# A change to a kernel

A Trainium2 kernel in raw Bass. Each change is traced through the code before it is run; then its result is given, and at the end why.

## The inputs

From the reference program:

~~~python
kernel_name = 'mk_early_fusion_embed_d4_tok_img1024_r4_740cde'
~~~

The reference program's inputs, by name, type and shape:

~~~text
x: float32 [4, 3, 96, 96]
x_txt: int32 [4, 512]
L0_tok_W: float32 [256, 768]
L0_tok_b: float32 [256]
L0_tok_cls_token: float32 [1, 1, 256]
L0_tok_pos_embedding: float32 [1, 37, 256]
L0_txt_emb: float32 [8000, 256]
L0_txt_in_proj_w: float32 [768, 256]
L0_txt_in_proj_b: float32 [768]
L0_txt_out_proj_w: float32 [256, 256]
L0_txt_out_proj_b: float32 [256]
L0_txt_w1: float32 [1024, 256]
L0_txt_b1: float32 [1024]
L0_txt_w2: float32 [256, 1024]
L0_txt_b2: float32 [256]
L0_txt_g1: float32 [256]
L0_txt_beta1: float32 [256]
L0_txt_g2: float32 [256]
L0_txt_beta2: float32 [256]
L0_attn_Wq: float32 [256, 256]
L0_attn_Wk: float32 [256, 256]
L0_attn_Wv: float32 [256, 256]
L0_attn_Wbeta: float32 [16, 256]
L0_attn_bbeta: float32 [16]
L0_attn_Wmix: float32 [16, 256]
L0_attn_bmix: float32 [16]
L0_attn_Wgate: float32 [8, 256]
L0_attn_bgate: float32 [8]
L0_attn_Wout: float32 [256, 256]
L0_attn_bout: float32 [256]
L0_attn_ln_g: float32 [256]
L0_attn_ln_b: float32 [256]
L0_ffn_index_b: int32 [512]
L0_ffn_index_t: int32 [512]
L0_ffn_sw1: float32 [128, 256]
L0_ffn_sb1: float32 [128]
L0_ffn_sw2: float32 [128, 256]
L0_ffn_sb2: float32 [128]
L0_ffn_sw3: float32 [256, 128]
L0_ffn_sb3: float32 [256]
L0_ffn_s_ln_g: float32 [128]
L0_ffn_s_ln_b: float32 [128]
L0_ffn_sg_w: float32 [1, 256]
L0_ffn_sg_b: float32 [1]
L0_ffn_eg_w: float32 [8, 256]
L0_ffn_eg_b: float32 [8]
L0_ffn_exp_bias: float32 [8]
L0_ffn_ew1: float32 [8, 128, 256]
L0_ffn_eb1: float32 [8, 128]
L0_ffn_ew2: float32 [8, 128, 256]
L0_ffn_eb2: float32 [8, 128]
L0_ffn_ew3: float32 [8, 256, 128]
L0_ffn_eb3: float32 [8, 256]
L0_ffn_sel_ln_g: float32 [128]
L0_ffn_sel_ln_b: float32 [128]
L1_attn_W_in: float32 [256, 1024]
L1_attn_b_in: float32 [1024]
L1_attn_conv_w: float32 [512, 1, 3]
L1_attn_conv_b: float32 [512]
L1_attn_Wa: float32 [512, 512]
L1_attn_ba: float32 [512]
L1_attn_Wb: float32 [512, 512]
L1_attn_bb: float32 [512]
L1_attn_Wc: float32 [512, 512]
L1_attn_bc: float32 [512]
L1_attn_Wo: float32 [512, 256]
L1_attn_bo: float32 [256]
L1_attn_gamma: float32 [256]
L1_attn_beta: float32 [256]
L1_ffn_W_gate_router: float32 [256, 8]
L1_ffn_expert_bias: float32 [8]
L1_ffn_Wg: float32 [8, 256, 192]
L1_ffn_Wu: float32 [8, 256, 192]
L1_ffn_Wd: float32 [8, 192, 256]
L1_ffn_Wg_s: float32 [256, 192]
L1_ffn_Wu_s: float32 [256, 192]
L1_ffn_Wd_s: float32 [192, 256]
L2_attn_Wk: float32 [256, 32]
L2_attn_Wv: float32 [256, 32]
L2_attn_Wq: float32 [8, 256, 32]
L2_attn_Wp: float32 [256, 256]
L2_attn_bp: float32 [256]
L2_ffn_weight: float32 [256, 256]
L2_ffn_aux_weight1: float32 [256, 256]
L2_ffn_aux_weight2: float32 [256, 256]
L2_ffn_bias: float32 [256]
L3_attn_g_norm: float32 [256]
L3_attn_w_qkv: float32 [256, 768]
L3_attn_b_qkv: float32 [768]
L3_attn_w_proj: float32 [256, 256]
L3_attn_b_proj: float32 [256]
L3_ffn_Ws: float32 [256, 8]
L3_ffn_bs: float32 [8]
L3_ffn_Wg: float32 [8, 256, 688]
L3_ffn_Wu: float32 [8, 256, 688]
L3_ffn_Wd: float32 [8, 688, 256]
~~~

## The kernel

This version passes the check below. Parts that the changes do not touch are left out, as marked.

~~~python
from contextlib import ExitStack
import concourse.bass as bass
from concourse import mybir
F32 = mybir.dt.float32
F32R = mybir.dt.float32r
I32 = mybir.dt.int32
U32 = mybir.dt.uint32
ALU = mybir.AluOpType
ACT = mybir.ActivationFunctionType
AX_X = mybir.AxisListType.X
P = 128
D = 256
KD = D // P
NB = 4
S_IMG = 37
S_TXT = 512
S = S_IMG + S_TXT
NT = NB * S
CH = 6
CN = NT // CH
RT = 18
RN = NT // RT
NE = 8
LANES = ((0, RN // 16 * 16), (RN // 16 * 16, RN))
BLOCKS = (2 * NT + NE * (P - 1)) // P
# ... lines 26 to 30 left out
class Chain:
    def __init__(self, engine, semaphore):
        self.engine, self.semaphore = engine, semaphore
        self.base, self.n, self.turn = 0, 0, None
# ... lines 35 to 38 left out
        self.base, self.n, self.turn = self.base + turns * self.per, 0, None
    def value(self):
        return self.base + self.n if self.turn is None else self.turn * self.per + (self.base + self.n)
    def step(self, instruction):
        self.n += 1
        instruction.then_inc(self.semaphore, 1)
        self.engine.wait_ge(self.semaphore, self.value())
class Scope:
    def __init__(self, nc, ctx, name):
        self.nc, self.ctx, self.name = nc, ctx, name
    def sb(self, name, shape, dt=F32):
        return self.ctx.enter_context(self.nc.sbuf_tensor(f"{self.name}_{name}", shape, dt))
    def ps(self, name, shape):
        return self.ctx.enter_context(self.nc.psum_tensor(f"{self.name}_{name}", shape, F32))
    def sem(self, name):
        handle = self.nc.alloc_semaphore(f"{self.name}_{name}")
        Scope.in_use.append(handle)
        return handle
# ... lines 57 to 61 left out
def chunk(t, k, i):
    return t[:, k, bass.ds(i * CN, CN)]
def both(t, i):
    return t[:, :, bass.ds(i * CN, CN)]
def bank(ps, i, rows=P, n=CN):
    return ps[0:rows, bass.ds(i, 1), 0:n].rearrange("p a n -> p (a n)")
# ... lines 68 to 83 stand in the diff
        self.sq_summed = sc.sem(tag + "_sq_summed")
# ... lines 85 to 171 stand in the diff
        self.nc, self.dram = nc, dram
        self.h = sc.sb("h", [P, KD, NT])
# ... lines 174 to 181 stand in the diff
        sc = Scope(nc, ctx, "cst")
        landed = sc.sem("landed")
        block = ctx.enter_context(nc.Block())
        @block.sync
        def _(sp):
            sp.dma_start(g.ident[:], g.dram["c_ident"]).then_inc(landed, 16)
            sp.wait_ge(landed, 16)
# ... lines 189 to 196 stand in the diff
    tb = top[:].rearrange("p (t a) -> p t a", a=1).to_broadcast(full)
    chain.step(nc.vector.tensor_tensor(ranked[:], scores, tb, ALU.is_ge))
    rb = rank[0:full[0], :].rearrange("p (a e) -> p a e", a=1).to_broadcast(full)
    chain.step(nc.vector.tensor_tensor(ranked[:], ranked[:], rb, ALU.mult))
    chain.step(nc.vector.tensor_reduce(top_rank[:], ranked[:], AX_X, ALU.max))
    kb = top_rank[:].rearrange("p (t a) -> p t a", a=1).to_broadcast(full)
# ... lines 203 to 205 left out
class Routes:
    def __init__(self, sc):
        self.slot = sc.sb("slot", [P, BLOCKS], I32)
        self.token = sc.sb("token", [P, BLOCKS], I32)
        self.gate = sc.sb("gate", [P, BLOCKS])
        self.need = sc.sb("need", [P, BLOCKS], I32)
def mixture(g, tag, w_name, F, kind, w_router, b_router, shared=None, out=None):
    nc, dram = g.nc, g.dram
    NF, FO, FT = hidden_tiles(F)
    FW = max(FT)
    W = 2 * KD * F + NF * D
# ... lines 217 to 223 left out
    X_BANK, Y_BANK, L_BANK, S_BANK = 5, 6, 7, 2
    RING, X_RING = 4, 8
    with ExitStack() as ctx:
        sc = Scope(nc, ctx, tag)
        routes = Routes(sc)
        w = sc.sb("w", [P, NX, W])
        ps = sc.ps("ps", [P, 8, 512])
# ... lines 231 to 240 left out
        bias = sc.sb("bias", [P, NE])
# ... lines 242 to 252 left out
        ones = sc.sb("ones", [P, NE])
# ... lines 254 to 262 left out
        low = sc.sb("low", [RN, 2 * RT])
# ... lines 264 to 270 left out
        value = sc.sb("value", [P, BLOCKS])
# ... lines 272 to 279 left out
        rstd = sc.sb("rstd", [RN, RT])
        nbias = sc.sb("nbias", [RN, RT])
        if shared:
            rows = sc.sb("rows", [RN, RT, D])
            base = sc.sb("base", [RN, RT, D])
            u_sb = sc.sb("u_sb", [P, 2, F])
            second = sc.sb("second", [RN, RT, D])
# ... lines 287 to 290 left out
        else:
# ... lines 292 to 297 left out
            second = w[0:RN, 2:4, :].rearrange("p e f -> p (e f)")[:, 0:RT * D].rearrange("p (t d) -> p t d", d=D)
        xg = [sc.sb(f"xg{b}", [P, D]) for b in range(X_RING)]
# ... lines 300 to 304 left out
        landed = sc.sem("landed")
# ... lines 306 to 312 left out
        std_ready = sc.sem("std_ready")
# ... lines 314 to 345 left out
        added = sc.sem("added")
# ... lines 347 to 401 left out
        def _(pe):
# ... lines 403 to 501 left out
            def down(q):
                n = size(q)
                if dense(q):
                    pe.wait_ge(ht_shared, q + 1)
                    of = w[:, NE, 2 * KD * F:W]
                else:
                    pe.wait_ge(ht_ready, (q - n_shared + 1) * NH)
                    of = w[:, bass.ds(number[q % 4] - 1, 1), 2 * KD * F:W].rearrange("p o f -> p (o f)")
# ... lines 510 to 549 left out
        def _(pool):
# ... lines 551 to 558 left out
            def fetch(j):
                after(pool, xt_turned, n_shared + j - X_RING + 1 if j >= X_RING else 0)
                nc.gpsimd.indirect_dma_start(xg[j % X_RING][:], None, dram["s_rows"], bass.IndirectOffsetOnAxis(
# ... lines 562 to 571 left out
            for j in range(BLOCKS):
# ... lines 573 to 577 left out
                nc.gpsimd.indirect_dma_start(dram["s_y"], bass.IndirectOffsetOnAxis(
                    ap=routes.slot[:, j:j + 1], axis=0), y[j % RING][:], None).then_inc(y_stored[j % RING], 16)
            for i, (lo, hi) in enumerate(tails):
# ... lines 581 to 584 left out
                else:
                    pool.wait_ge(second_landed[i], 32)
                    nc.gpsimd.tensor_tensor(second[:, lo:hi, :], second[:, lo:hi, :], first[:, lo:hi, :],
                                            ALU.add).then_inc(half_sum, 1)
        @block.scalar
        def _(act):
            def deviations(i):
# ... lines 592 to 598 stand in the diff
                if not shared:
                    after(act, row_stored[i % 5], 32 * (i // 5))
                for t in range(lo, hi):
                    nc.scalar.activation(rows[:, t if shared else t % 15, :], ps[0:RN, t % 6, 0:D], ACT.Identity,
                                         bias=nbias[:, t:t + 1], scale=rstd[:, t:t + 1]).then_inc(rows_ready, 1)
# ... lines 604 to 645 left out
            def copy_y(q):
# ... lines 647 to 649 left out
                else:
# ... lines 651 to 654 left out
                    nc.scalar.activation(y[j % RING][:], ps[:, Y_BANK, 0:D], ACT.Copy,
                                         scale=routes.gate[:, j:j + 1]).then_inc(y_copied, 1)
# ... lines 657 to 668 left out
            for i, (lo, hi) in enumerate(tails):
                for a, b in LANES:
                    nc.scalar.dma_start(second[a:b, lo:hi, :], s_second[a:b, lo:hi, :]).then_inc(second_landed[i], 16)
        @block.vector
        def _(dve):
# ... lines 674 to 690 left out
            def reciprocals(i):
                lo, hi = groups[i]
                dve.wait_ge(std_ready, i + 1)
# ... lines 694 to 703 left out
            raw = ps[0:RN, L_BANK, 0:RT * NE].rearrange("p (t e) -> p t e", e=NE)
            by_token = rstd[:].rearrange("p (t a) -> p t a", a=1).to_broadcast([RN, RT, NE])
            eb = bias[0:RN, :].rearrange("p (a e) -> p a e", a=1).to_broadcast([RN, RT, NE])
            if kind == "L1":
                v.tensor_tensor(lg[:], raw, by_token, ALU.mult).then_inc(act_in, 1)
# ... lines 709 to 843 left out
def biased_experts(g, tag, x, out_t, first_e, N, chunks, width, gated):
    nc, dram = g.nc, g.dram
    H = P
    CH, CN, NT = chunks, width, chunks * width
    def chunk(t, k, i):
        return t[:, k, bass.ds(i * CN, CN)]
    def both(t, i):
        return t[:, :, bass.ds(i * CN, CN)]
    with ExitStack() as ctx:
        sc = Scope(nc, ctx, tag)
# ... lines 854 to 856 left out
        vec = [sc.sb(f"vec{b}", [P, 6]) for b in range(2)]
# ... lines 858 to 861 left out
        sq = sc.sb("sq", [P, NT])
        rstd = sc.sb("rstd", [P, NT])
# ... lines 864 to 875 left out
        mean_ready = sc.sem("mean_ready")
        centred = sc.sem("centred")
        squared = sc.sem("squared")
        var_ready = sc.sem("var_ready")
        eps_added = sc.sem("eps_added")
        recip_done = sc.sem("recip_done")
        rstd_ready = sc.sem("rstd_ready")
# ... lines 883 to 961 left out
        def _(act):
            def up(e, b, visit):
                with nc.scalar.Fori(0, CH // 2) as cc:
                    act.wait_ge(w_landed[b], (visit + 1) * n_loads)
                    for j in range(2):
                        act.wait_ge(a_ready, e * CH + cc * 2 + (j + 1))
                        nc.scalar.activation(act_a[:, j, :], ps_a[j][:, 0:CN], ACT.Silu,
                                             bias=vec[b][:, 0:1]).then_inc(silu_done, 1)
                    for j in range(2):
                        act.wait_ge(centred, e * CH + cc * 2 + (j + 1))
                        at = bass.ds((cc * 2 + j) * CN, CN)
                        nc.scalar.activation(sq[:, at], hid[b][:, at], ACT.Square).then_inc(squared, 1)
            def var(e, b, visit):
                act.wait_ge(recip_done, e + 1)
                nc.scalar.activation(rstd[:], rstd[:], ACT.Sqrt).then_inc(rstd_ready, 1)
            def out(e, b, visit):
                act.wait_ge(z_scaled, e + 1)
                nc.scalar.activation(z[:], z[:], ACT.Identity, scale=vec[b][:, 2:3],
                                     bias=vec[b][:, 3:4]).then_inc(z_ready, 1)
            schedule(nc.scalar, up, out, var)
        @block.gpsimd
        def _(pool):
            def var(e, b, visit):
                pool.wait_ge(w_landed[b], (visit + 1) * n_loads)
                pool.wait_ge(rstd_ready, e + 1)
                nc.gpsimd.tensor_tensor(z[:], hid[b][:], rstd[:], ALU.mult).then_inc(z_scaled, 1)
            schedule(nc.gpsimd, lambda *a: None, lambda *a: None, var)
        @block.vector
        def _(dve):
# ... lines 991 to 995 left out
            def up(e, b, visit):
                with nc.vector.Fori(0, CH // 2) as cc:
                    dve.wait_ge(w_landed[b], (visit + 1) * n_loads)
                    for j in range(2):
                        dve.wait_ge(silu_done, e * CH + cc * 2 + (j + 1))
                        dve.wait_ge(b_ready, e * CH + cc * 2 + (j + 1))
# ... lines 1002 to 1004 left out
                    for j in range(2):
                        dve.wait_ge(mean_ready, e * CH + cc * 2 + (j + 1))
                        at = hid[b][:, bass.ds((cc * 2 + j) * CN, CN)]
                        nc.vector.tensor_tensor(at, at, ps_m[j][:, 0:CN], ALU.subtract).then_inc(centred, 1)
            def out(e, b, visit):
                with nc.vector.Fori(0, CH) as c:
                    dve.wait_ge(y_ready, e * CH + c + 1)
                    dve.wait_ge(h_added, e * CH + c + 1)
                    for m in range(KD):
                        p, bias = ps_y[:, m, 0:CN], vec[b][:, 4 + m:5 + m]
# ... lines 1015 to 1020 left out
                    dve.wait_ge(y_used, e * CH + c + 2)
                    nc.vector.tensor_tensor(both(out_t, c), both(out_t, c), part[:], ALU.add).then_inc(h_added, 1)
            def var(e, b, visit):
                with nc.vector.Fori(0, CH // 2) as cc:
                    for j in range(2):
                        dve.wait_ge(var_ready, e * CH + cc * 2 + (j + 1))
                        nc.vector.tensor_scalar(rstd[:, bass.ds((cc * 2 + j) * CN, CN)], ps_m[j][:, 0:CN],
                                                1.0e-5, None, ALU.add).then_inc(eps_added, 1)
                dve.wait_ge(eps_added, e * CH + (CH + 2))
                nc.vector.reciprocal(rstd[:], rstd[:]).then_inc(recip_done, 1)
# ... lines 1031 to 1033 left out
        sc = Scope(g.nc, ctx, "f0")
# ... lines 1035 to 1042 left out
def select(g, xs, ys, row):
    nc, dram = g.nc, g.dram
    with ExitStack() as ctx:
        sc = Scope(nc, ctx, "f0r")
        w = sc.sb("w", [P, KD, NE + 1])
        bias = sc.sb("bias", [P, NE + 1])
# ... lines 1049 to 1064 left out
        top = sc.sb("top", [P, SEL_T])
# ... lines 1066 to 1069 left out
        ps = sc.ps("ps", [P, 8, 512])
        landed = sc.sem("landed")
# ... lines 1072 to 1079 left out
        logits = sc.sem("logits")
        act_in = sc.sem("act_in")
        act_done = sc.sem("act_done")
        gates = sc.sem("gates")
        gates_turned = sc.sem("gates_turned")
# ... lines 1085 to 1091 stand in the diff
                 (bias[:], dram["f0_router_b"].to_broadcast([P, NE + 1])),
                 (ebias[:], dram["L0_ffn_exp_bias"].to_broadcast([P, NE])), (rank[:], dram["c_rank"])]
        @block.sync
        def _(sp):
            for a, b in loads:
# ... lines 1097 to 1111 left out
        def _(pe):
            ln.tensor(nc, pe)
            pe.wait_ge(ln.normed, CH)
            pe.wait_ge(ln.std_ready, CH)
            for t in range(RT):
                if t >= 3:
                    pe.wait_ge(rows_copied, t - 2)
                for k in range(KD):
                    mm = nc.tensor.transpose(ps[0:RN, t % 3, k * P:(k + 1) * P],
                                             g.xn[:, k, t * RN:(t + 1) * RN], g.ident[:])
# ... lines 1122 to 1128 left out
            pe.wait_ge(landed, 16 * len(loads))
# ... lines 1130 to 1160 left out
        def _(dve):
# ... lines 1162 to 1164 left out
            dve.wait_ge(landed, 16 * len(loads))
# ... lines 1166 to 1194 left out
            v.tensor_tensor(ex[:], top[:], lg[:, :, NE:NE + 1].rearrange("p t a -> p (t a)"),
                            ALU.subtract).then_inc(act_in, 1)
# ... lines 1197 to 1204 left out
    nc, dram = g.nc, g.dram
    with ExitStack() as ctx:
        sc = Scope(nc, ctx, "f0w")
        rows = sc.sb("rows", [P, SEL_T, D])
        ps = sc.ps("ps", [P, SEL_T, 512])
# ... lines 1210 to 1231 left out
def add_extra(g):
    nc, dram = g.nc, g.dram
    TB = 512 // RN
    groups = [(t, min(t + TB, RT)) for t in range(0, RT, TB)]
    with ExitStack() as ctx:
        sc = Scope(nc, ctx, "f0x")
        rows = sc.sb("rows", [RN, RT, D])
        ps = sc.ps("ps", [P, 8, 512])
        landed = sc.sem("landed")
        turned = sc.sem("turned")
        added = sc.sem("added")
# ... lines 1243 to 1249 left out
        def _(pe):
            pe.wait_ge(landed, 32)
            for i, (lo, hi) in enumerate(groups):
                if i >= 4:
                    pe.wait_ge(added, (i - 3) * KD)
                for t in range(lo, hi):
                    for k in range(KD):
                        mm = nc.tensor.transpose(ps[:, i % 4 * KD + k, (t - lo) * RN:(t - lo + 1) * RN],
                                                 rows[:, t, k * P:(k + 1) * P], g.ident[0:RN, 0:RN])
                mm.then_inc(turned, 1)
        @block.vector
        def _(dve):
            for i, (lo, hi) in enumerate(groups):
                dve.wait_ge(turned, i + 1)
# ... lines 1264 to 1279 stand in the diff
            for dst, s in loads:
                sp.dma_start(dst, s).then_inc(landed, 16)
            if weights is not None and 0 in which:
                weights.sync(sp)
            if loads:
                sp.wait_ge(landed, 16 * len(loads))
        @block.tensor
        def _(pe):
# ... lines 1288 to 1294 stand in the diff
        def _(act):
            ln.scalar(nc, act)
            if weights is not None:
# ... lines 1298 to 1310 stand in the diff
        self.w_in = [sc.sb(f"w_in{n}", [P, KD, 1024], F32R) for n in range(2)]
        self.abc = [sc.sb(f"abc{n}", [P, 3, 4, 512], F32R) for n in range(2)]
        self.raw_in = early.sb("raw_in", [P, KD, 1024])
        self.raw = early.sb("raw", [P, 3, 4, 512])
        self.landed = [early.sem(f"raw_landed{n}") for n in range(4)]
        self.high = [early.sem(f"high{n}") for n in range(4)]
    def tensors(self, n):
        if n == 0:
            return self.raw_in[:], self.w_in[0][:], self.w_in[1][:]
        return self.raw[:, n - 1], self.abc[0][:, n - 1], self.abc[1][:, n - 1]
    def sync(self, sp):
        for n, name in enumerate(("W_in", "Wa", "Wb", "Wc")):
            sp.dma_start(self.tensors(n)[0], self.g.dram["L1_attn_" + name]).then_inc(self.landed[n], 16)
    def scalar(self, act, which):
        for n in which:
            raw, high, _ = self.tensors(n)
# ... lines 1327 to 1336 stand in the diff
    KI = I // P
    with ExitStack() as ctx:
        sc = Scope(nc, ctx, "s1")
        wo = sc.sb("wo", [P, KI, D])
        vec = sc.sb("vec", [P, 28])
        b_in, conv_b = vec[:, 0:8], vec[:, 8:12]
        b_abc = [vec[:, 12 + 4 * n:16 + 4 * n] for n in range(3)]
        bo, norm_g, norm_b = (sc.sb(n, [P, KD]) for n in ("bo", "norm_g", "norm_b"))
        conv_w = sc.sb("conv_w", [P, KI, 3])
        xg = sc.sb("xg", [P, KD, NT])
        with ExitStack() as mid:
            w = ScanWeights(g, sc, Scope(nc, mid, "s1m"))
# ... lines 1349 to 1356 stand in the diff
    N = 276
    W = 2 * N
    ring, takes = {}, {}
    for b in range(NB + 2):
# ... lines 1361 to 1371 left out
    for kinds in (("p", "g", "a", "b", "c"), ("out",)):
        mine = [key for key in keys if key[0] in kinds]
        for n, key in enumerate(mine):
            takes[key] = n + 1
    with ExitStack() as ctx:
        sc = Scope(nc, ctx, "sb")
# ... lines 1378 to 1383 left out
        ps = sc.ps("ps", [P, 4, 2, 512])
# ... lines 1385 to 1462 left out
        def _(act):
            ac = nc.scalar
            def upper_x(b):
                if b >= 2:
                    act.wait_ge(filled, ring["g", b - 2, KI - 1] + 1)
                ac.copy(xh[:, b % 2, :, 0:S], tokens(xg, b)).then_inc(xh_done, 1)
# ... lines 1469 to 1614 left out
def three_matrices(g):
    nc, dram = g.nc, g.dram
    with ExitStack() as ctx:
        sc = Scope(nc, ctx, "t2")
        w = sc.sb("w", [P, 3, KD, D])
        bias = sc.sb("bias", [P, KD])
# ... lines 1621 to 1625 left out
        ps = [sc.ps(f"ps{j}", [P, KD, 512]) for j in range(2)]
        ready = sc.sem("ready")
        moved = sc.sem("moved")
        added = sc.sem("added")
        block = ctx.enter_context(nc.Block())
        src, dst = (g.xn, x1, x2), (x1, x2, x3)
        @block.tensor
        def _(pe):
            for n in range(3):
                with nc.tensor.Fori(0, CH // 2) as cc:
                    for j in range(2):
                        pe.wait_ge(moved, cc * 2 + (n * CH + j + 1))
# ... lines 1638 to 1644 left out
        def _(act):
            nc.scalar.copy(x3[:, 0, 0:1], g.ident[:, 0:1]).then_inc(moved, 2)
            for n in range(3):
                with nc.scalar.Fori(0, CH // 2) as cc:
                    for j in range(2):
                        act.wait_ge(ready, cc * 2 + (n * CH + j + 1))
                        if n < 2:
                            last = nc.scalar.copy(both(dst[n], cc * 2 + j), ps[j][:, :, 0:CN])
                        else:
                            for m in range(KD):
                                last = nc.scalar.activation(chunk(x3, m, cc * 2 + j), ps[j][:, m, 0:CN], ACT.Tanh,
                                                            bias=bias[:, m:m + 1])
                        last.then_inc(moved, 1)
        @block.vector
        def _(dve):
            with nc.vector.Fori(0, CH) as i:
                dve.wait_ge(moved, i + (2 * CH + 3))
                nc.vector.tensor_tensor(both(g.h, i), both(g.h, i), both(x3, i), ALU.add).then_inc(added, 1)
class QueryWeights:
    LOADS = 9
    def __init__(self, g, sc, early):
        self.g = g
        self.wq = sc.sb("wq", [P, KD, 4, P])
        self.wk = sc.sb("wk", [P, KD, P])
        self.wv = sc.sb("wv", [P, KD, 64])
        self.wo = sc.sb("wo", [P, KD, D])
        self.bo = sc.sb("bo", [P, KD])
        self.rows = sc.sb("rows", [P, 4])
        self.den = sc.sb("den", [P, 4, 32])
        self.spread = sc.sb("spread", [P, 4, 4, P], F32R)
        self.ident = sc.sb("ident_r", [P, P], F32R)
        self.mask_q = sc.sb("mask_q", [P, P], F32R)
        self.mask_k = sc.sb("mask_k", [P, P], F32R)
        self.mask_w = sc.sb("mask_w", [P, P + 2], F32R)
        self.landed_r = sc.sem("landed_r")
        self.raw_q = early.sb("raw_q", [P, KD, D])
        self.raw_k = early.sb("raw_k", [P, KD, P])
        self.pairs = early.sb("pairs", [P, 4, 16])
        self.junk = early.sb("junk", [P, 2, 64])
        self.landed = early.sem("w_landed")
        self.zeroed = early.sem("zeroed")
        self.rows_done = early.sem("rows_done")
# ... lines 1687 to 1698 left out
    def gpsimd(self, pool, which):
        po = self.g.nc.gpsimd
        po.memset(self.mask_w[:].bitcast(F32), 0.0).then_inc(self.zeroed, 1)
        for t, name in ((self.ident[:], "c_ident"), (self.mask_q[:], "c_mask_q"), (self.mask_k[:], "c_mask_k")):
            po.dma_start(t, self.g.dram[name]).then_inc(self.landed_r, 16)
        pool.wait_ge(self.zeroed, 1)
        po.dma_start(self.mask_w[:, 1:P + 1], self.g.dram["c_mask_q"]).then_inc(self.landed_r, 16)
        po.memset(self.spread[:].bitcast(F32), 0.0).then_inc(self.zeroed, 1)
# ... lines 1707 to 1712 stand in the diff
        columns = lambda n: eye[:].rearrange("p (h d) -> p h d", d=n)
        for n, (size, lo, hi) in enumerate(((64, 0, 32), (64, 32, 64), (64, 32, 34), (32, 16, 32))):
            a = P // size
            ac.activation(self.junk[:, 0, 0:a * (hi - lo)].rearrange("p (a b) -> p a b", a=a),
                          columns(size)[:, :, lo:hi], ACT.Identity, accum_out=self.rows[:, n:n + 1]).then_inc(self.rows_done, 1)
            act.wait_ge(self.rows_done, n + 1)
        act.wait_ge(self.zeroed, 4)
        for p in range(4):
            dims = 32 * (p % 2)
            ones = 32 - dims
            for copy in range(4):
                ac.copy(self.den[:, p, 8 * copy + 2 * p:8 * copy + 2 * p + 2],
                        columns(64)[:, :, ones:ones + 1].rearrange("p i a -> p (i a)"))
            to = self.spread[:, p].rearrange("p t (i r) -> p t i r", r=64)[:, :, :, dims:dims + 32]
            at = self.pairs[:, :, 2 * p:2 * p + 2].rearrange("p t (i a) -> p t i a", a=1)
            ac.copy(to, at.to_broadcast([P, 4, 2, 32]))
# ... lines 1729 to 1733 left out
def query_attention(g):
    nc = g.nc
    with ExitStack() as ctx:
        sc = Scope(nc, ctx, "q2")
        with ExitStack() as early:
            w = QueryWeights(g, sc, Scope(nc, early, "q2w"))
            layer_norm(g, "q2n", g.h, g.xn, weights=w, which=(0,))
        query_stream(g, w, g.xn)
def query_stream(g, w, src):
# ... lines 1743 to 1752 left out
    SCALE = D ** -0.5
# ... lines 1754 to 1791 left out
        sc = Scope(nc, ctx, "q2s")
# ... lines 1793 to 2046 left out
            def spread(b, half):
                pe.wait_ge(rec_split, b + 1)
                free("S", b, half)
                o = slot("S", b, half)
                for n in range(2):
                    for t in range(NTL):
                        mm = mm_(o[:, n, t * P:(t + 1) * P], w.spread[:, 2 * half + n, t, :], rec_r[:, 1, 0:P],
                                 start=True, stop=True)
                mm.then_inc(filled, 1)
# ... lines 2056 to 2263 left out
def text_attention(g, w, src, dst):
# ... lines 2265 to 2268 left out
    G = 16 // HG
# ... lines 2270 to 2309 left out
        sc = Scope(nc, ctx, "ta")
# ... lines 2311 to 2483 left out
            def spread(b, half):
                pe.wait_ge(rec_split, b + 1)
                free(("S", b, half))
                o = slot(("S", b, half))
                for n in range(2):
                    for t in range(NTL):
                        mm = mm_(o[:, n, t * P:(t + 1) * P], w.spread[:, 2 * half + n, t, :], rec_r[:, 1, :],
                                 start=True, stop=True)
                mm.then_inc(filled, 1)
# ... lines 2493 to 2639 left out
    def __init__(self, g, sc, early):
        self.g = g
        self.wq = sc.sb("wq", [P, KD, 4 * P], F32R)
        self.wk = sc.sb("wk", [P, KD, 4 * P], F32R)
        self.wv = sc.sb("wv", [P, KD, 2, 2, 64], F32R)
        self.wq_low = sc.sb("wq_low", [P, KD, 4 * P], F32R)
        self.wk_low = sc.sb("wk_low", [P, KD, 4 * P], F32R)
        self.wv_low = sc.sb("wv_low", [P, KD, 2, 2, 64], F32R)
        self.wo = sc.sb("wo", [P, KD, D])
        self.bias = sc.sb("bias", [P, 3, 4])
        self.bv = sc.sb("bv", [P, 2, P])
        self.bo = sc.sb("bo", [P, KD])
        self.rows = sc.sb("rows", [P, 3])
        self.den = sc.sb("den", [P, 4, 32])
        self.spread = sc.sb("spread", [P, 4, 4, P], F32R)
        self.raw_q = early.sb("raw_q", [P, KD, D])
        self.raw_k = early.sb("raw_k", [P, KD, D])
        self.raw_v = early.sb("raw_v", [P, KD, 512])
        self.raw_bias = early.sb("raw_bias", [P, 2, KD])
        self.raw_bv = early.sb("raw_bv", [P, 512])
        self.twice = early.sb("twice", [P, 2, P])
        self.pairs = early.sb("pairs", [P, 4, 16])
        self.junk = early.sb("junk", [P, 2, 64])
        self.landed = early.sem("text_landed")
        self.zeroed = early.sem("text_zeroed")
        self.twice_done = early.sem("text_twice_done")
        self.bias_ready = early.sem("text_bias_ready")
        self.bias_done = early.sem("text_bias_done")
        self.upper_done = early.sem("text_upper_done")
        self.rows_done = early.sem("text_rows_done")
# ... lines 2670 to 2687 left out
    def gpsimd(self, pool):
        po = self.g.nc.gpsimd
        for n, (raw, high, low) in enumerate(((self.raw_q, self.wq, self.wq_low), (self.raw_k, self.wk, self.wk_low))):
            pool.wait_ge(self.upper_done, 2 * n + 2)
            for c in range(2):
                for k in range(KD):
                    at = lambda t: t[:, k].rearrange("p (h c d) -> p h c d", c=2, d=16)[:, :, c, :]
                    po.tensor_tensor(at(low), raw[:, k].rearrange("p (h d) -> p h d", d=16), at(high).bitcast(F32),
                                     ALU.subtract)
        pool.wait_ge(self.upper_done, 8)
        for a in range(2):
            for k in range(KD):
                at = lambda t: t[:, k, a].rearrange("p k (h d) -> p k h d", d=16)
                raw = self.raw_v[:, k, :].rearrange("p (k a h d) -> p k a h d", k=2, a=2, d=32)[:, :, a, :, 0:16]
                po.tensor_tensor(at(self.wv_low), raw, at(self.wv).bitcast(F32), ALU.subtract)
# ... lines 2703 to 2711 left out
        ac, eye = self.g.nc.scalar, self.g.ident
# ... lines 2713 to 2732 left out
        for raw, to in ((self.raw_q, self.wq), (self.raw_k, self.wk)):
# ... lines 2734 to 2749 left out
    nc, dram = g.nc, g.dram
# ... lines 2751 to 2755 left out
        sc = Scope(nc, ctx, "em")
# ... lines 2757 to 2764 left out
        vec = sc.sb("vec", [P, 2, KD])
        pos_img = sc.sb("pos_img", [P, KD, S_IMG])
        ps = sc.ps("ps", [P, 6, 512])
        ps_i = sc.ps("ps_i", [P, KD, 512])
        idx_landed = sc.sem("idx_landed")
        landed = sc.sem("landed")
# ... lines 2771 to 2847 left out
def text_block(g):
    nc, dram = g.nc, g.dram
    NX = NB * S_TXT
    F = 4 * D
    NF = F // P
    with ExitStack() as ctx:
        sc = Scope(nc, ctx, "tx")
# ... lines 2855 to 2857 left out
        vec = sc.sb("vec", [P, 5, KD])
# ... lines 2859 to 2867 left out
        layer_norm(g, "to", r1, xt, vec[:, 3, :], vec[:, 4, :], chunks=NB, width=S_TXT,
                   final=lambda k, i: g.h[:, k, bass.ds(i * S + S_IMG, S_TXT)])
def relu_ffn(g, x, out, w1, w2, b1, b2, NF):
    nc = g.nc
    with ExitStack() as ctx:
        sc = Scope(nc, ctx, "tf")
# ... lines 2874 to 2881 left out
        def at(t, k, b):
            return t[:, k, bass.ds(b * S_TXT, S_TXT)]
# ... lines 2884 to 2904 left out
        def _(act):
            nc.scalar.copy(hid[:, 0, 0:1], g.ident[:, 0:1]).then_inc(hid_done, 2)
            with nc.scalar.Fori(0, NB) as b:
                for f in range(NF):
                    act.wait_ge(h_ready, b * NF + (f + 1))
                    nc.scalar.activation(hid[:, f % 2, :], ps_h[f % 2][:], ACT.Relu,
                                         bias=b1[:, f:f + 1]).then_inc(hid_done, 1)
# ... lines 2912 to 2929 left out
def full_attention(g):
    nc, dram = g.nc, g.dram
    tiles = [(s, min(P, S - s)) for s in range(0, S, P)]
    NTL = len(tiles)
    cuts = [(0, 512), (512, S)]
    scale = D ** -0.5 * 1.0986122886681098
# ... lines 2936 to 2943 left out
    with ExitStack() as ctx:
        sc = Scope(nc, ctx, "a3")
        w = sc.sb("w", [P, KD, 3 * D])
        wp = sc.sb("wp", [P, KD, D])
        vec = sc.sb("vec", [P, 4, KD])
        bv = sc.sb("bv", [P, D])
        rope = sc.sb("rope", [P, 2, S])
# ... lines 2951 to 2958 stand in the diff
        tmp = sc.sb("tmp", [P, S])
        v = sc.sb("v", [P, NTL, D])
        prob = sc.sb("prob", [P, 2, S])
        prob_t = sc.sb("prob_t", [P, NTL, S])
        small = sc.sb("small", [P, NTL, 3])
        o_sb = sc.sb("o_sb", [P, KD, S])
        ps = sc.ps("ps", [P, SLOTS, 1024])
# ... lines 2966 to 2973 left out
        added = sc.sem("added")
# ... lines 2975 to 2979 left out
        def _(pool):
            with nc.gpsimd.Fori(0, NB) as b:
                pool.wait_ge(xb_used, b + 1)
                nc.gpsimd.tensor_copy(xb[:], x[:, :, bass.ds(b * S, S)]).then_inc(xb_ready, 1)
# ... lines 2984 to 2990 left out
        def _(pe):
            with nc.tensor.Fori(0, NB) as b:
                pe.wait_ge(xb_ready, b + 1)
                for n, (kind, t) in enumerate(units):
# ... lines 2995 to 3000 left out
                    if kind in "QK":
                        col = (0 if kind == "Q" else D) + t * P
# ... lines 3003 to 3041 left out
        def _(act):
            with nc.scalar.Fori(0, NB) as b:
                for n, (kind, t) in enumerate(units):
# ... lines 3045 to 3048 left out
                    if kind in "QK":
                        c = 0 if kind == "Q" else 1
                        last = nc.scalar.activation(raw[:, c, t, :], s[:, 0:S], ACT.Identity,
                                                    bias=vec[:, 1 + c, t:t + 1])
                    elif kind == "S":
                        start, rows = tiles[t]
                        act.wait_ge(max_done, b * NTL + (t + 1))
                        last = nc.scalar.activation(prob[0:rows, t % 2, :], s[0:rows, 0:S], ACT.Exp,
                                                    bias=small[0:rows, t, 0:1], scale=scale,
# ... lines 3058 to 3127 left out
def delta_net(g):
    nc, dram = g.nc, g.dram
    H, DH, J, C, CW, CS = 8, 32, 2, 9, 61, 64
    HJ, E, NP, HM = H * J, DH + 1, 5, H // 2
# ... lines 3132 to 3151 left out
        sc = Scope(nc, ctx, "dn")
# ... lines 3153 to 3158 left out
        vec = sc.sb("vec", [P, 3, KD])
        diff = sc.sb("diff", [32 + HJ, P])
        loads = [(w_qk[:], dram["dn_wqk"]), (w_v[:], dram["dn_wvg"][:, :, 0:D]), (vec16[:], dram["dn_vec16"]),
                 (vec[:], dram["dn_vec"]), (diff[32:32 + HJ], dram["c_diff"]),
                 (b_gate[:], dram["L0_attn_bgate"].rearrange("a h -> h a"))]
# ... lines 3164 to 3746 left out
    to = np.arange(P)
# ... lines 3748 to 3769 left out
    spread = np.zeros((P, 8, P), np.float32)
# ... lines 3771 to 3780 left out
    e, f, _ = wd.shape
# ... lines 3782 to 3788 left out
    at = np.arange(S_TXT, dtype=np.float32)[:, None]
# ... lines 3790 to 3795 left out
    rope = np.stack([np.round(np.cos(turn)), np.round(np.sin(turn))]).transpose(2, 0, 1)
# ... lines 3797 to 3822 left out
    col = lambda n: x[n].reshape(-1, P).T
# ... lines 3824 to 3903 left out
    arrays, dram = {}, {}
    for name, value in laid.items():
        value = np.ascontiguousarray(value)
        arrays[f"in_{name}"] = value
        dram[name] = nc.dram_tensor(f"in_{name}", value.shape, mybir.dt.from_np(value.dtype),
                                    kind="ExternalInput").ap()
# ... lines 3910 to 3913 left out
~~~

## The check

Each version is built for the chip and then run in the instruction-level simulator with its race detector on. The run must end, and the outputs must be finite and agree with the reference within bounds. A version can fail by a data race, a semaphore race, a deadlock, NaN or inf, wrong values, a read of memory that it has not written, or a refusal by the build. The simulator fills memory that was never written with NaN and refuses most reads of bytes that still belong to an earlier tile. The race detector takes semaphore waits and drains, with what follows from them, as order. Queue order serves between TensorE's matmuls and transposes, except in the row-tile case below; on another engine it does not order a compute instruction's write after an earlier compute instruction's read, whatever the distance. It also counts as data races, when nothing orders them, two engines on one PSUM bank and 32-partition quadrant, reads included; two matmuls from different row tiles of one tiling mode into one bank and quadrant; and two Pool instructions in which different Q7 cores both read or both write the same 16 partitions, the cores being counted from each operand's start partition. A wait on an engine's compute instruction covers its earlier compute instructions. Most reads of SBUF or PSUM bytes last written under another tensor's name are refused, padding included.

## Change 1, to the kernel above

~~~diff
--- before.py
+++ after.py
@@ -68,16 +68,19 @@
 def bank2(ps, i, blocks, n=CN):
     return ps[:, bass.ds(i, 1), 0:n].to_broadcast([P, blocks, n])
 class LayerNorm:
-    def __init__(self, sc, tag, src, out, avg, ident, eps, ps, gamma=None, beta=None, rms=False,
-                 chunks=CH, width=CN, final=None):
+    def __init__(self, sc, tag, src, out, g, ps, gamma=None, beta=None, chunks=CH, width=CN, final=None,
+                 second=None, add_to=None):
         self.n, self.w = chunks, width
         self.tile = RN if width == CN else P
         self.tiles = width // self.tile
         self.final = final or (lambda k, i: self.at(self.out, k, i))
-        self.src, self.out, self.avg, self.ident, self.ps = src, out, avg, ident, ps
-        self.eps, self.gamma, self.beta, self.rms = eps, gamma, beta, rms
+        self.src, self.out, self.avg, self.ident, self.ps, self.eps = src, out, g.avg, g.ident, ps, g.eps
+        self.gamma, self.beta, self.second, self.add_to = gamma, beta, second, add_to
+        self.sets = 1 if second is None else 2
         self.sq = sc.sb(tag + "_sq", [P, KD, chunks * width])
-        self.rstd = sc.sb(tag + "_rstd", [P, chunks, self.tiles])
+        self.rstd = sc.sb(tag + "_rstd", [P, chunks, self.sets, self.tiles])
+        self.diag = sc.sb(tag + "_diag", [P, 2, self.sets, width])
+        self.warm = sc.sb(tag + "_warm", [P, 1])
         self.mean_ready = sc.sem(tag + "_mean_ready")
         self.centred = sc.sem(tag + "_centred")
         self.squared = sc.sem(tag + "_squared")
@@ -85,87 +88,127 @@
         self.var_ready = sc.sem(tag + "_var_ready")
         self.std_ready = sc.sem(tag + "_std_ready")
         self.rstd_ready = sc.sem(tag + "_rstd_ready")
+        self.laid_out = sc.sem(tag + "_laid_out")
+        self.spread_2 = sc.sem(tag + "_spread_2")
+        self.scaled_2 = sc.sem(tag + "_scaled_2")
         self.spread = sc.sem(tag + "_spread")
         self.scaled = sc.sem(tag + "_scaled")
         self.normed = sc.sem(tag + "_normed")
     def at(self, t, k, i):
-        return t[:, k, bass.ds(i * self.w, self.w)]
-    def of_chunk(self, i):
-        return self.rstd[0:self.tile, bass.ds(i, 1), :].rearrange("p a t -> p (a t)")
+        return t[:, k, i * self.w:(i + 1) * self.w]
     def all(self, t, i):
-        return t[:, :, bass.ds(i * self.w, self.w)]
+        return t[:, :, i * self.w:(i + 1) * self.w]
     def tensor(self, nc, pe):
-        if not self.rms:
-            with nc.tensor.Fori(0, self.n) as i:
-                for k in range(KD):
-                    mm = nc.tensor.matmul(bank(self.ps, i, P, self.w), self.avg[:], self.at(self.src, k, i),
-                                          start=(k == 0), stop=(k == KD - 1))
-                mm.then_inc(self.mean_ready, 1)
+        mm_ = nc.tensor.matmul
+        r = self.tile
+        for i in range(self.n):
+            for k in range(KD):
+                mm = mm_(bank(self.ps, i, P, self.w), self.avg[:], self.at(self.src, k, i), start=(k == 0),
+                         stop=(k == KD - 1))
+            mm.then_inc(self.mean_ready, 1)
         def variance(i):
             pe.wait_ge(self.sq_summed, i + 1)
             if i >= 2:
                 pe.wait_ge(self.std_ready, i - 1)
             for t in range(self.tiles):
-                at = i * self.w + t * self.tile
-                mm = nc.tensor.matmul(self.ps[0:self.tile, 6 + i % 2, t:t + 1], self.sq[:, 0, at:at + self.tile],
-                                      self.avg[:, 0:1], start=True, stop=True)
+                at = i * self.w + t * r
+                mm = mm_(self.ps[0:r, 6 + i % 2, t:t + 1], self.sq[:, 0, at:at + r], self.avg[:, 0:1], start=True,
+                         stop=True)
             mm.then_inc(self.var_ready, 1)
-        variance(0)
-        variance(1)
-        for i in range(self.n):
-            if i + 2 < self.n:
-                variance(i + 2)
-            pe.wait_ge(self.rstd_ready, i + 1)
-            for t in range(self.tiles):
-                one = self.rstd[0:self.tile, i, t:t + 1].to_broadcast([self.tile, P])
-                mm = nc.tensor.matmul(self.ps[:, i, t * self.tile:(t + 1) * self.tile], one,
-                                      self.ident[0:self.tile, 0:self.tile], start=True, stop=True)
-            mm.then_inc(self.spread, 1)
-    def gpsimd(self, nc, pool):
-        with nc.gpsimd.Fori(0, self.n) as i:
-            pool.wait_ge(self.squared, i + 1)
-            nc.gpsimd.tensor_tensor(self.at(self.sq, 0, i), self.at(self.sq, 0, i), self.at(self.sq, 1, i),
-                                    ALU.add).then_inc(self.sq_summed, 1)
+        def spread(i, n):
+            return mm_(self.ps[:, i, 0:self.w], self.avg[0:r, :], self.diag[0:r, i % 2, n, :], start=True, stop=True)
+        for i in range(self.n + 2):
+            if i < self.n:
+                variance(i)
+            if 0 <= i - 1 < self.n:
+                pe.wait_ge(self.laid_out, i)
+                if self.second is not None:
+                    spread(i - 1, 1).then_inc(self.spread_2, 1)
+                else:
+                    spread(i - 1, 0).then_inc(self.spread, 1)
+            if self.second is not None and i >= 2:
+                pe.wait_ge(self.scaled_2, i - 1)
+                spread(i - 2, 0).then_inc(self.spread, 1)
+    def gpsimd(self, nc, pool, landed=()):
+        for i in range(self.n + 5):
+            if i < self.n:
+                pool.wait_ge(self.squared, i + 1)
+                nc.gpsimd.tensor_tensor(self.at(self.sq, 0, i), self.at(self.sq, 0, i), self.at(self.sq, 1, i),
+                                        ALU.add).then_inc(self.sq_summed, 1)
+            n = i - 5
+            if n >= 0 and self.gamma is not None:
+                for sem, value in landed if n == 0 else ():
+                    pool.wait_ge(sem, value)
+                pool.wait_ge(self.scaled, n + 1)
+                for k in range(KD):
+                    last = nc.gpsimd.tensor_scalar(self.final(k, n), self.at(self.out, k, n), self.gamma[:, k:k + 1],
+                                                   self.beta[:, k:k + 1], ALU.mult, ALU.add)
+                last.then_inc(self.normed, 1)
+            if n >= 0 and self.second is not None and self.second[3] is not None:
+                pool.wait_ge(self.scaled_2, n + 1)
+                for k in range(KD):
+                    to = self.at(self.second[0], k, n)
+                    nc.gpsimd.tensor_scalar(to, to, self.second[3][:, k:k + 1], None, ALU.add)
     def scalar(self, nc, act):
-        for i in range(self.n):
-            if not self.rms:
+        ac = nc.scalar
+        r = self.tile
+        ac.activation(self.warm[:], self.eps[:, 0:1], ACT.Sqrt)
+        for i in range(self.n + 3):
+            if i < self.n:
                 act.wait_ge(self.centred, i + 1)
-            nc.scalar.activation(self.all(self.sq, i), self.all(self.src if self.rms else self.out, i),
-                                 ACT.Square).then_inc(self.squared, 1)
-        for i in range(self.n):
-            act.wait_ge(self.var_ready, i + 1)
-            nc.scalar.activation(self.of_chunk(i), self.ps[0:self.tile, 6 + i % 2, 0:self.tiles], ACT.Sqrt,
-                                 bias=self.eps[0:self.tile]).then_inc(self.std_ready, 1)
-    def vector(self, nc, dve):
-        if not self.rms:
-            with nc.vector.Fori(0, self.n) as i:
+                ac.activation(self.all(self.sq, i), self.all(self.out, i), ACT.Square).then_inc(self.squared, 1)
+            n = i - 2
+            if 0 <= n < self.n:
+                act.wait_ge(self.var_ready, n + 1)
+                v = self.ps[0:r, 6 + n % 2, 0:self.tiles]
+                if self.second is not None:
+                    e, col = self.second[1], 2 if self.second[1] == 1.0e-5 else 3
+                    ac.activation(self.rstd[0:r, n, 1, :], v, ACT.Sqrt, scale=(1.0 + e) / 65536,
+                                  bias=self.eps[0:r, col:col + 1])
+                last = ac.activation(self.rstd[0:r, n, 0, :], v, ACT.Sqrt, scale=1.0 / 65536, bias=self.eps[0:r, 1:2])
+                last.then_inc(self.std_ready, 1)
+            n = i - 3
+            if n >= 0:
+                act.wait_ge(self.rstd_ready, n + 1)
+                if n >= 2:
+                    act.wait_ge(self.spread, n - 1)
+                for s in range(self.sets):
+                    for t in range(self.tiles):
+                        last = ac.activation(self.diag[0:r, n % 2, s, t * r:(t + 1) * r], self.ident[0:r, 0:r],
+                                             ACT.Identity, scale=self.rstd[0:r, n, s, t:t + 1])
+                last.then_inc(self.laid_out, 1)
+    def vector(self, nc, dve, landed=()):
+        ve = nc.vector
+        r = self.tile
+        for i in range(self.n + 5):
+            if i < self.n:
                 dve.wait_ge(self.mean_ready, i + 1)
-                nc.vector.tensor_tensor(self.all(self.out, i), self.all(self.src, i), bank2(self.ps, i, KD, self.w),
-                                        ALU.subtract).then_inc(self.centred, 1)
-        def invert(i):
-            dve.wait_ge(self.std_ready, i + 1)
-            r = self.of_chunk(i)
-            nc.vector.reciprocal(r, r).then_inc(self.rstd_ready, 1)
-        def scale(i):
-            dve.wait_ge(self.spread, i + 1)
-            last = nc.vector.tensor_tensor(self.all(self.out, i), self.all(self.src if self.rms else self.out, i),
-                                           bank2(self.ps, i, KD, self.w), ALU.mult)
-            if self.gamma is not None:
-                last.then_inc(self.scaled, 1)
-                dve.wait_ge(self.scaled, i + 1)
+                ve.tensor_tensor(self.all(self.out, i), self.all(self.src, i), bank2(self.ps, i, KD, self.w),
+                                 ALU.subtract).then_inc(self.centred, 1)
+            n = i - 3
+            if 0 <= n < self.n:
+                dve.wait_ge(self.std_ready, n + 1)
+                of = self.rstd[0:r, n].rearrange("p s t -> p (s t)")
+                ve.reciprocal(of, of).then_inc(self.rstd_ready, 1)
+            n = i - 4
+            if self.second is not None and 0 <= n < self.n:
+                for sem, value in landed if n == 0 else ():
+                    dve.wait_ge(sem, value)
+                to, _, gamma, _ = self.second
+                dve.wait_ge(self.spread_2, n + 1)
                 for k in range(KD):
-                    o, f = self.at(self.out, k, i), self.final(k, i)
-                    g = self.gamma[:, k:k + 1]
-                    if self.beta is None:
-                        last = nc.vector.tensor_scalar(f, o, g, None, ALU.mult)
-                    else:
-                        last = nc.vector.tensor_scalar(f, o, g, self.beta[:, k:k + 1], ALU.mult, ALU.add)
-            last.then_inc(self.normed, 1)
-        invert(0)
-        with nc.vector.Fori(0, self.n - 1) as i:
-            invert(i + 1)
-            scale(i)
-        scale(self.n - 1)
+                    last = ve.scalar_tensor_tensor(self.at(to, k, n), self.at(self.out, k, n), gamma[:, k:k + 1],
+                                                   self.ps[:, n, 0:self.w], ALU.mult, ALU.mult)
+                last.then_inc(self.scaled_2, 1)
+            n = i - 5 if self.second is not None else i - 4
+            if 0 <= n < self.n:
+                dve.wait_ge(self.spread, n + 1)
+                ve.tensor_tensor(self.all(self.out, n), self.all(self.out, n), bank2(self.ps, n, KD, self.w),
+                                 ALU.mult).then_inc(self.scaled if self.gamma is not None else self.normed, 1)
+        if self.add_to is not None:
+            for n in range(self.n):
+                dve.wait_ge(self.normed, n + 1)
+                ve.tensor_tensor(self.all(self.add_to, n), self.all(self.add_to, n), self.all(self.out, n), ALU.add)
 class Shared:
     def __init__(self, nc, ctx, dram):
         sc = Scope(nc, ctx, "g")
@@ -174,8 +217,7 @@
         self.xn = sc.sb("xn", [P, KD, NT])
         self.avg = sc.sb("avg", [P, P])
         self.ident = sc.sb("ident", [P, P])
-        self.eps5 = sc.sb("eps5", [P, 1])
-        self.eps6 = sc.sb("eps6", [P, 1])
+        self.eps = sc.sb("eps", [P, 4])
 def load_constants(g):
     nc = g.nc
     with ExitStack() as ctx:
@@ -189,8 +231,8 @@
         @block.vector
         def _(dve):
             nc.vector.memset(g.avg[:], 1.0 / D)
-            nc.vector.memset(g.eps5[:], 1.0e-5)
-            nc.vector.memset(g.eps6[:], 1.0e-6)
+            for n, eps in enumerate((1.0e-5, 1.0e-5 / 65536, 1.0e-10 / 65536, 1.0e-11 / 65536)):
+                nc.vector.memset(g.eps[:, n:n + 1], eps)
 def first_of_max(nc, chain, scores, top, ranked, hot, rank, top_rank, full=(RN, RT, NE)):
     full = list(full)
     chain.step(nc.vector.tensor_reduce(top[:], scores, AX_X, ALU.max))
@@ -592,7 +634,7 @@
                 lo, hi = groups[i]
                 act.wait_ge(stat_ready, i + 1)
                 nc.scalar.activation(rstd[:, lo:hi], mv[:, lo:hi, 1], ACT.Sqrt,
-                                     bias=g.eps5[0:RN]).then_inc(std_ready, 1)
+                                     bias=g.eps[0:RN, 0:1]).then_inc(std_ready, 1)
             def normalize(i):
                 lo, hi = groups[i]
                 act.wait_ge(norm_ready, i + 1)
@@ -1085,7 +1127,7 @@
         copied = sc.sem("copied")
         gates_stored = sc.sem("gates_stored")
         own = sc.sem("own")
-        ln = LayerNorm(sc, "ln", g.h, g.xn, g.avg, g.ident, g.eps5, ps)
+        ln = LayerNorm(sc, "ln", g.h, g.xn, g, ps)
         block = ctx.enter_context(nc.Block())
         half = RT // 2
         loads = [(idx_i[:], dram["f0_index"]), (w[:], dram["f0_router_w"]),
@@ -1264,16 +1306,14 @@
                 for k in range(KD):
                     o = g.h[:, k, lo * RN:hi * RN]
                     nc.vector.tensor_tensor(o, o, ps[:, i % 4 * KD + k, 0:(hi - lo) * RN], ALU.add).then_inc(added, 1)
-def layer_norm(g, tag, src, out, gamma=None, beta=None, rms=False, loads=(), add_to=None,
-               chunks=CH, width=CN, final=None, weights=None, which=()):
+def layer_norm(g, tag, src, out, gamma=None, beta=None, loads=(), add_to=None, chunks=CH, width=CN, final=None,
+               weights=None, which=(), second=None):
     nc = g.nc
     with ExitStack() as ctx:
         sc = Scope(nc, ctx, tag)
         ps = sc.ps("ps", [P, 8, 512])
         landed = sc.sem("landed")
-        added = sc.sem("added")
-        ln = LayerNorm(sc, "ln", src, out, g.avg, g.ident, g.eps6 if rms else g.eps5, ps, gamma, beta, rms, chunks,
-                       width, final)
+        ln = LayerNorm(sc, "ln", src, out, g, ps, gamma, beta, chunks, width, final, second, add_to)
         block = ctx.enter_context(nc.Block())
         @block.sync
         def _(sp):
@@ -1288,7 +1328,7 @@
             ln.tensor(nc, pe)
         @block.gpsimd
         def _(pool):
-            ln.gpsimd(nc, pool)
+            ln.gpsimd(nc, pool, [(landed, 16 * len(loads))] if loads else [])
             if weights is not None:
                 weights.gpsimd(pool, which)
         @block.scalar
@@ -1298,13 +1338,9 @@
                 weights.scalar(act, which)
         @block.vector
         def _(dve):
-            if loads and gamma is not None:
-                dve.wait_ge(landed, 16 * len(loads))
-            ln.vector(nc, dve)
-            if add_to is not None:
-                with nc.vector.Fori(0, CH) as i:
-                    dve.wait_ge(ln.normed, i + 1)
-                    nc.vector.tensor_tensor(both(add_to, i), both(add_to, i), both(out, i), ALU.add).then_inc(added, 1)
+            ln.vector(nc, dve, [(landed, 16 * len(loads))] if loads else [])
+            if weights is not None:
+                weights.vector(dve, which)
 class ScanWeights:
     def __init__(self, g, sc, early):
         self.g = g
@@ -1327,10 +1363,15 @@
             act.wait_ge(self.landed[n], 16)
             self.g.nc.scalar.copy(high, raw).then_inc(self.high[n], 1)
     def gpsimd(self, pool, which):
-        for n in which:
+        for n in which[::2]:
             raw, high, low = self.tensors(n)
             pool.wait_ge(self.high[n], 1)
             self.g.nc.gpsimd.tensor_tensor(low, raw, high.bitcast(F32), ALU.subtract)
+    def vector(self, dve, which):
+        for n in which[1::2]:
+            raw, high, low = self.tensors(n)
+            dve.wait_ge(self.high[n], 1)
+            self.g.nc.vector.tensor_tensor(low, raw, high.bitcast(F32), ALU.subtract)
 def gated_scan(g):
     nc, dram = g.nc, g.dram
     I = 512
@@ -1349,8 +1390,8 @@
             layer_norm(g, "s1n", g.h, g.xn, loads=(
                 (wo[:], dram["L1_attn_Wo"]), (vec[:, 0:24], dram["s1_vec"]),
                 (bo[:], dram["L1_attn_bo"]), (norm_g[:], dram["L1_attn_gamma"]),
-                (norm_b[:], dram["L1_attn_beta"]), (conv_w[:], dram["L1_attn_conv_w"])), weights=w, which=(0, 1))
-            layer_norm(g, "s1o", g.xn, xg, norm_g, norm_b, weights=w, which=(2, 3))
+                (norm_b[:], dram["L1_attn_beta"]), (conv_w[:], dram["L1_attn_conv_w"])), weights=w, which=(0, 1, 2, 3),
+                second=(xg, 1.0e-5, norm_g, norm_b))
         scan_batches(g, w, xg, b_in, conv_w, conv_b, b_abc, wo, bo, KI)
 def scan_batches(g, w, xg, b_in, conv_w, conv_b, b_abc, wo, bo, KI):
     nc = g.nc
@@ -1707,6 +1748,8 @@
         po.memset(self.den[:], 0.0).then_inc(self.zeroed, 1)
         eye = self.g.ident[:].rearrange("p (t c h) -> p t c h", c=2, h=16)
         po.tensor_tensor(self.pairs[:], eye[:, :, 0, :], eye[:, :, 1, :], ALU.add).then_inc(self.zeroed, 1)
+    def vector(self, dve, which):
+        pass
     def scalar(self, act, which):
         ac, eye = self.g.nc.scalar, self.g.ident
         act.wait_ge(self.landed, 16 * self.LOADS)
@@ -2951,8 +2994,8 @@
         x = sc.sb("x", [P, KD, NT])
         layer_norm(g, "a3n", g.h, g.xn, loads=(
             (w[:], dram["L3_attn_w_qkv"]), (wp[:], dram["L3_attn_w_proj"]), (vec[:], dram["a3_vec"]),
-            (bv[:], dram["a3_bv"].to_broadcast([P, D])), (rope[:], dram["c_rope"])))
-        layer_norm(g, "a3r", g.xn, x, vec[:, 0, :], None, rms=True)
+            (bv[:], dram["a3_bv"].to_broadcast([P, D])), (rope[:], dram["c_rope"])),
+            second=(x, 1.0e-6, vec[:, 0, :], None))
         xb = sc.sb("xb", [P, KD, S])
         raw = sc.sb("raw", [P, 2, KD, S])
         rot = sc.sb("rot", [P, 2, KD, S])
~~~

### Trace

1. The hunks in order.
 - `LayerNorm.__init__`: takes `g`, `second`, `add_to`; `rstd` becomes [P, chunks, sets, tiles]; `diag` and `warm` are added, with semaphores `laid_out`, `spread_2`, `scaled_2`.
 - `tensor`: loops unrolled; spread becomes `avg` times `diag` into bank i, once or twice.
 - `gpsimd`: takes over gamma/beta and adds the second beta.
 - `scalar`: Sqrt scaled by 1/65536; builds `diag`.
 - `vector`: one skewed loop, plus `add_to`.
 - `Shared`/`load_constants`: `eps` [P,4] replaces `eps5` and `eps6`; mixture and select follow.
 - `layer_norm`: passes `landed` to Pool and DVE, and calls `weights.vector`.
 - `ScanWeights`: low parts split over Pool and DVE; `QueryWeights.vector` is a pass.
 - `gated_scan`, `full_attention`: two norms fused by `second`.

2. Is the algebra right? `avg` is 1/256. In `spread`, out[p,j] = sum over r of (1/256)*diag[r,j], which is diag[j,j]/256. `rstd` = 1/sqrt(v/65536 + 1e-5/65536) = 256/sqrt(v+1e-5), so the factor cancels. Column block t of `diag` is `ident` scaled by `rstd[0:r,n,s,t:t+1]`, so token t*r+j gets its own value and off-diagonals are 0. All `3*122 = 366` or `4*128 = 512` columns are written before PE reads them.

3. Is the fused norm equal to two norms? After the first, the mean is 0 and the mean square is v/(v+e1). The combined factor is 1/sqrt(v + e2(v+e1)) = 1/sqrt(v(1+e2)+e1*e2). The code has scale (1+e)/65536 and bias column 2 = 1e-10/65536 for e=1e-5, column 3 = 1e-11/65536 for 1e-6. Both match. RMS needs no centring, and the centred rows serve.

4. Does the skew deadlock in second mode, n=6? PE i=0 runs variance(0). PE i=1 runs variance(1), then waits laid_out 1. ACT trip 3 gives it: square(3) needs centred 4, std(1) needs var_ready 2 (already issued), diag(0) needs rstd_ready 1. DVE trip 3 does subtract(3), then reciprocal(0) on std_ready 1 from ACT trip 2. PE then issues spread(0,1). PE i=2: variance(2) wants std_ready 1; spread(1,1) wants laid_out 2 from ACT trip 4, whose std(2) wants var_ready 3, already issued. spread(0,0) wants scaled_2 1 from DVE trip 4, which needs std_ready 2 and spread_2 1. Every one is earlier.

5. Middle and last trips. ACT trip 5: std(3) wants var_ready 4 (PE i=3, behind spread(0,0)); diag(2) wants spread 1, which is that spread. DVE trip 5 wants std_ready 3, spread_2 2, spread 1, all given by PE i=2. PE i=7, the last, issues only spread(5,0) after scaled_2 6; DVE trip 9 gives scaled_2 6 and trip 10 scales chunk 5. ACT trip 8 builds diag(5) after spread 4, from PE i=5. Ranges n+2, n+3 and n+5 each reach index n-1. In single mode with n=4, PE i=4 issues spread(3,0), and DVE ends at trip 7. No cycle forms.

6. Can `diag` be overwritten early? Slot n%2: diag(2) waits `spread` >= 1, i.e. spread(0,0). spread(0,1) is earlier on PE, and a wait covers earlier instructions. Both sets are free.

7. PSUM. Bank n holds the mean, read by subtract(n); spread(n,1) follows through centred, squared, sq_summed, var_ready, std, reciprocal, laid_out. spread(n,0) waits scaled_2 n+1, incremented on the k=1 `scalar_tensor_tensor`, covering k=0. Banks 6 and 7: variance(i) waits std_ready i-1, on the second of two ACT reads. Each output is a single start=True matmul, which overwrites, so cleared bits in neighbouring columns do no harm.

8. Same-engine order on DVE: scale(n) overwrites out(n), which second(n) read. Is queue order all there is? No: scaled_2 goes to PE, spread returns, and DVE waits `spread` n+1. `Square` reads out(n) too and lies upstream in that chain. `add_to` waits `normed`, which also follows the reads of src.

9. Pool reads `self.second[3]` (`norm_b`), but its `landed` wait sits under `self.gamma is not None`, and gamma is None for s1n. Is that a read before the DMA? Pool waits `scaled_2` n+1; DVE waited `landed` 96 before second(0), whose completion increments `scaled_2`. The order follows transitively. With gamma set, Pool itself waits `landed` at n==0. The last Pool adds have no semaphore; `xg` is next used in a later Block, and no reader shares this one. Pool's operands all start at partition 0, so each core keeps to its own 16 partitions.

10. Operand legality. `scalar_tensor_tensor` has SBUF in0, pointer gamma in SBUF and a single PSUM in1; the Trainium skill on PSUM forbids only two PSUM tensor inputs. Pool touches only SBUF. Spread has K=122 or 128, M=128, N at most 512: one bank. The reciprocal's view `p s t -> p (s t)` is contiguous, every element written by two ACT instructions before std_ready. `warm` reads initialised `eps`.

11. Weights: which=(0,1,2,3). `sync` loads all four since 0 is in it; ACT makes high(n); Pool takes 0 and 2, DVE 1 and 3, each on `high[n]` >= 1, disjoint outputs. DVE's inputs start at partition 0, one quadrant. `QueryWeights` has the new method.

12. Space in s1: four 17568 B tensors (h, xn, xg, sq) 70272; weights 65536; raw 32768; wo 4096; diag 5856; rest about 1.5 KB. Near 180000 B against the roughly 208 KiB the Trainium skill gives as usable. Text and select grow by only about 4 and 3 KB; their totals cannot be formed.

13. Select: PE waits normed 6 and std_ready 6 before reusing banks 0 to 2; with gamma None, `normed` comes from DVE's scale. Both counts still arrive. Its `ln` calls in DVE and Pool are left out; default `landed=()` suits them.

14. Weighing: no open fault. The riskiest new access is Pool's read of `norm_b` without its own `landed` wait, closed by `pool.wait_ge(self.scaled_2, n + 1)` behind DVE's `landed` wait. Remaining doubt lies in unprinted callers and space totals. The forecast is a pass.

Verdict before the run: it passes the check (chance of passing: 84 in 100).

### Result

The version passed the check. It also gave the right result on a Trainium2 chip.

## Why change 1 passed

A near version was refused by the build:

~~~text
AssertionError: ran out of SBUF while allocating tensor dc_yt (dt.float32[128, 2, 640]); need 5120B, have 4576B (base=224768, top=229344)
  line 3770, in program: delta_net(g)
  line 3757, in delta_net: core(mid)
  line 3249, in core: yt = sc.sb("yt", [P, KD, NP * P])
  line 50, in sb: return self.ctx.enter_context(self.nc.sbuf_tensor(f"{self.name}_{name}", shape, dt))
~~~

From that version to this one (the hunks that bear on the fault; 8 others are left out):

~~~diff
--- before.py
+++ after.py
@@ -69,15 +69,13 @@
     return ps[:, bass.ds(i, 1), 0:n].to_broadcast([P, blocks, n])
 class LayerNorm:
-    def __init__(self, sc, tag, src, out, g, eps, ps, gamma=None, beta=None, chunks=CH, width=CN, final=None,
-                 second=None, merged=None, add_to=None):
+    def __init__(self, sc, tag, src, out, g, ps, gamma=None, beta=None, chunks=CH, width=CN, final=None,
+                 second=None, add_to=None):
         self.n, self.w = chunks, width
         self.tile = RN if width == CN else P
         self.tiles = width // self.tile
         self.final = final or (lambda k, i: self.at(self.out, k, i))
-        self.src, self.out, self.avg, self.ones, self.ident, self.ps = src, out, g.avg, g.ones, g.ident, ps
-        self.eps, self.gamma, self.beta, self.second, self.add_to = eps, gamma, beta, second, add_to
-        self.merged = merged
+        self.src, self.out, self.avg, self.ident, self.ps, self.eps = src, out, g.avg, g.ident, ps, g.eps
+        self.gamma, self.beta, self.second, self.add_to = gamma, beta, second, add_to
         self.sets = 1 if second is None else 2
-        self.eps_1, self.eps_2 = g.eps5, g.eps55 if merged else g.eps56
         self.sq = sc.sb(tag + "_sq", [P, KD, chunks * width])
         self.rstd = sc.sb(tag + "_rstd", [P, chunks, self.sets, self.tiles])
@@ -119,5 +117,5 @@
             mm.then_inc(self.var_ready, 1)
         def spread(i, n):
-            return mm_(self.ps[:, i, 0:self.w], self.ones[0:r, :], self.diag[0:r, i % 2, n, :], start=True, stop=True)
+            return mm_(self.ps[:, i, 0:self.w], self.avg[0:r, :], self.diag[0:r, i % 2, n, :], start=True, stop=True)
         for i in range(self.n + 2):
             if i < self.n:
@@ -160,10 +163,8 @@
                 v = self.ps[0:r, 6 + n % 2, 0:self.tiles]
                 if self.second is not None:
-                    ac.activation(self.rstd[0:r, n, 1, :], v, ACT.Sqrt, scale=1.0 + self.second[1], bias=self.eps_2[0:r])
-                if self.merged is not None:
-                    last = ac.activation(self.rstd[0:r, n, 0, :], v, ACT.Sqrt, scale=1.0 + self.merged,
-                                         bias=self.eps_2[0:r])
-                else:
-                    last = ac.activation(self.rstd[0:r, n, 0, :], v, ACT.Sqrt, bias=self.eps_1[0:r])
+                    e, col = self.second[1], 2 if self.second[1] == 1.0e-5 else 3
+                    ac.activation(self.rstd[0:r, n, 1, :], v, ACT.Sqrt, scale=(1.0 + e) / 65536,
+                                  bias=self.eps[0:r, col:col + 1])
+                last = ac.activation(self.rstd[0:r, n, 0, :], v, ACT.Sqrt, scale=1.0 / 65536, bias=self.eps[0:r, 1:2])
                 last.then_inc(self.std_ready, 1)
             n = i - 3
@@ -217,8 +218,5 @@
         self.avg = sc.sb("avg", [P, P])
         self.ident = sc.sb("ident", [P, P])
-        self.eps5 = sc.sb("eps5", [P, 1])
-        self.ones = sc.sb("ones", [P, P])
-        self.eps55 = sc.sb("eps55", [P, 1])
-        self.eps56 = sc.sb("eps56", [P, 1])
+        self.eps = sc.sb("eps", [P, 4])
 def load_constants(g):
     nc = g.nc
@@ -234,8 +232,6 @@
         def _(dve):
             nc.vector.memset(g.avg[:], 1.0 / D)
-            nc.vector.memset(g.eps5[:], 1.0e-5)
-            nc.vector.memset(g.ones[:], 1.0)
-            nc.vector.memset(g.eps55[:], 1.0e-10)
-            nc.vector.memset(g.eps56[:], 1.0e-11)
+            for n, eps in enumerate((1.0e-5, 1.0e-5 / 65536, 1.0e-10 / 65536, 1.0e-11 / 65536)):
+                nc.vector.memset(g.eps[:, n:n + 1], eps)
 def first_of_max(nc, chain, scores, top, ranked, hot, rank, top_rank, full=(RN, RT, NE)):
     full = list(full)
~~~

The place most easily broken is SBUF space under `delta_net`, where the tensors of `Shared` are still held. The message names `dc_yt`: `need 5120B, have 4576B`, short by 544 bytes. The near version kept `ones` (512 bytes per partition) and three [P, 1] eps tensors in `Shared`. This version has `self.eps = sc.sb("eps", [P, 4])` and spreads with `self.avg[0:r, :]`, so no ones matrix is held.

If each tensor takes a multiple of 32 bytes (likely; the allocator's granularity is not printed), those tensors took 512 + 96 = 608 bytes and now take 32. The 576 saved exceed 544 by 32. Unpadded, only 508 would be saved, too little. The earlier kernel's `eps5` and `eps6` took 64, exactly 544 less than 608, so it would have just fitted. The other `delta_net` allocations are taken as unchanged, since the diff shows none.

Using `avg` divides by 256. The Sqrt's `scale=1.0 / 65536` and `bias=self.eps[0:r, 1:2]` make the reciprocal 256 times larger, which restores the value. The deciding rule, that live tensors must fit below `top=229344`, comes from the message.

The trace in hindsight. Steps 2 and 3 decided the values, steps 4 to 9 the order. Step 12 summed s1 and named text and select but never `delta_net`, the tight place; the pass settles its open space doubt.

Step 5 is false: "all given by PE i=2". `std_ready` 3 comes from ACT trip 4, after `var_ready` 3 from PE i=2; the order holds. Step 7 is false for the mean banks: "Each output is a single start=True matmul". The mean takes KD = 2 matmuls with `start=(k == 0)`. Step 12 used the Trainium skill's roughly 208 KiB; the message shows base 224768 and top 229344. Step 13 rested on left-out calls.

To carry over. When a change adds tensors to a scope held for the whole program, as `Shared` is here, compare that scope's padded size with the passing version's, and count it against the tightest later stage as well as the edited ones.
